# Banded attention: accumulation flags of the score-maximum and value-gathering matmuls, and the order in which key blocks are visited

A Trainium2 kernel in Tile, reviewed for correctness before it was run.

## The reference

~~~python
import numpy as np
import jax
import jax.numpy as jnp
def _softmax(x, axis=-1):
    return jax.nn.softmax(x, axis=axis)
def _gelu(x):
    return jax.nn.gelu(x, approximate=True)
def _silu(x):
    return jax.nn.silu(x)
def _sigmoid(x):
    return jax.nn.sigmoid(x)
def _layernorm(x, axis=-1, eps=1e-05):
    m = jnp.mean(x, axis=axis, keepdims=True)
    v = jnp.var(x, axis=axis, keepdims=True)
    return (x - m) / jnp.sqrt(v + eps)
def _scatter_add(tgt, idx, src, axis=0):
    return tgt.at[idx].add(src)
def _segment_sum(src, seg, n):
    return jax.ops.segment_sum(src, seg, n)
kernel_name = 'mk_xattn_ffn_d1_seqx_r4_750c02'
def setup_inputs(seed: int=0):
    np.random.seed(seed)
    _w = jnp.asarray
    def _rec_inputs():
        import jax
        import jax.numpy as jnp
        _rk = jax.random.key(seed)
        x = 7.22e-05 + 1 * jax.random.normal(jax.random.fold_in(_rk, 1), (16, 128, 512), jnp.float32)
        _lenS = 128 - jax.random.randint(jax.random.fold_in(_rk, 7), (16,), 0, max(1, 128 // 4) + 1, jnp.int32)
        _lenS2 = 128 - jax.random.randint(jax.random.fold_in(_rk, 8), (16,), 0, max(1, 128 // 4) + 1, jnp.int32)
        _ctx_2048P = jax.random.normal(jax.random.fold_in(_rk, 11), (16, 16, 512), jnp.float32)
        _ctx_2048c = jax.random.dirichlet(jax.random.fold_in(_rk, 511), 0.3 * jnp.ones((16,), jnp.float32), (16, 128))
        _ctx_2048t = jnp.einsum('bsk,bkd->bsd', _ctx_2048c, _ctx_2048P)
        _ctx_2048t = _ctx_2048t * jax.lax.rsqrt(jnp.mean(jnp.square(_ctx_2048t)) + 1e-12) * 0.953939
        ctx_2048 = 4.13588e-05 + 0.999923 * (_ctx_2048t + 0.3 * jax.random.normal(jax.random.fold_in(_rk, 611), (16, 128, 512), jnp.float32))
        return (x, ctx_2048)
    x, ctx_2048 = _rec_inputs()
    def _L0_xattn_setup():
        import jax, jax.numpy as jnp
        import numpy as np
        N, E, T, H = (8, 128, 512, 8)
        key = jax.random.key(seed)
        ks = jax.random.split(key, 6)
        s = 1.0 / np.sqrt(E)
        return {'mask': jax.random.normal(ks[0], (N, E, T), jnp.float32), 'encodings': jax.random.normal(ks[1], (N, E, T), jnp.float32), 'w_in': jax.random.normal(ks[2], (3 * E, E), jnp.float32) * s, 'b_in': jnp.zeros((3 * E,), jnp.float32), 'w_out': jax.random.normal(ks[3], (E, E), jnp.float32) * s, 'b_out': jnp.zeros((E,), jnp.float32), 'w_ct': jax.random.normal(ks[4], (E, E), jnp.float32) * s, 'b_ct': jnp.zeros((E,), jnp.float32), 'local_size': 64}
    _L0_xattn_all = _L0_xattn_setup()
    _L0_xattn_in = {k: v for k, v in _L0_xattn_all.items() if k in ('w_in', 'b_in', 'w_out', 'b_out', 'w_ct', 'b_ct')}
    del _L0_xattn_all
    def _L0_ffn_setup():
        import jax, jax.numpy as jnp
        import numpy as np
        TOPK = 2
        NORM_TOPK = True
        SCALE = 1.0
        EPS = 1e-09
        key = jax.random.key(seed)
        ks = jax.random.split(key, 9)
        h, i, E = (512, 256, 16)
        std = 0.02
        return {'x': jax.random.normal(ks[0], (1, 512, h), jnp.float32), 'Wr': jax.random.normal(ks[1], (E, h), jnp.float32) * std, 'bias': jnp.zeros((E,), jnp.float32), 'Wg': jax.random.normal(ks[2], (E, h, i), jnp.float32) * std, 'Wu': jax.random.normal(ks[3], (E, h, i), jnp.float32) * std, 'Wd': jax.random.normal(ks[4], (E, i, h), jnp.float32) * std, 'sWg': jax.random.normal(ks[5], (h, i), jnp.float32) * std, 'sWu': jax.random.normal(ks[6], (h, i), jnp.float32) * std, 'sWd': jax.random.normal(ks[7], (i, h), jnp.float32) * std}
    _L0_ffn_all = _L0_ffn_setup()
    _L0_ffn_in = {k: v for k, v in _L0_ffn_all.items() if k in ('Wr', 'bias', 'Wg', 'Wu', 'Wd', 'sWg', 'sWu', 'sWd')}
    del _L0_ffn_all
    return {'x': x, 'ctx_2048': ctx_2048, 'L0_xattn_w_in': _L0_xattn_in['w_in'], 'L0_xattn_b_in': _L0_xattn_in['b_in'], 'L0_xattn_w_out': _L0_xattn_in['w_out'], 'L0_xattn_b_out': _L0_xattn_in['b_out'], 'L0_xattn_w_ct': _L0_xattn_in['w_ct'], 'L0_xattn_b_ct': _L0_xattn_in['b_ct'], 'L0_ffn_Wr': _L0_ffn_in['Wr'], 'L0_ffn_bias': _L0_ffn_in['bias'], 'L0_ffn_Wg': _L0_ffn_in['Wg'], 'L0_ffn_Wu': _L0_ffn_in['Wu'], 'L0_ffn_Wd': _L0_ffn_in['Wd'], 'L0_ffn_sWg': _L0_ffn_in['sWg'], 'L0_ffn_sWu': _L0_ffn_in['sWu'], 'L0_ffn_sWd': _L0_ffn_in['sWd']}
def reference(x, ctx_2048, L0_xattn_w_in, L0_xattn_b_in, L0_xattn_w_out, L0_xattn_b_out, L0_xattn_w_ct, L0_xattn_b_ct, L0_ffn_Wr, L0_ffn_bias, L0_ffn_Wg, L0_ffn_Wu, L0_ffn_Wd, L0_ffn_sWg, L0_ffn_sWu, L0_ffn_sWd):
    import jax
    import jax.numpy as jnp
    def _L0_xattn_ref(mask, encodings, w_in, b_in, w_out, b_out, w_ct, b_ct, local_size):
        import jax, jax.numpy as jnp
        import numpy as np
        N, E, T, H = (8, 128, 512, 8)
        n, e, t = mask.shape
        d = e // H
        x = jnp.transpose(mask, (0, 2, 1))
        qkv = x @ w_in.T + b_in
        q, k, v = jnp.split(qkv, 3, axis=-1)
        q = q.reshape(n, t, H, d)
        k = k.reshape(n, t, H, d)
        v = v.reshape(n, t, H, d)
        scores = jnp.einsum('bqhd,bkhd->bhqk', q, k) / jnp.sqrt(jnp.asarray(d, q.dtype))
        idx = jnp.arange(t)
        band = jnp.abs(idx[:, None] - idx[None, :]) <= local_size
        neg = jnp.asarray(jnp.finfo(scores.dtype).min, scores.dtype)
        scores = jnp.where(band[None, None], scores, neg)
        attn = jax.nn.softmax(scores, axis=-1)
        o = jnp.einsum('bhqk,bkhd->bqhd', attn, v).reshape(n, t, e)
        o = o @ w_out.T + b_out
        o = jnp.transpose(o, (0, 2, 1))
        y = jax.nn.relu(o) * encodings
        out = jnp.einsum('nit,io->not', y, w_ct) + b_ct[None, :, None]
        return out
    def _L0_ffn_ref(x, Wr, bias, Wg, Wu, Wd, sWg, sWu, sWd):
        import jax, jax.numpy as jnp
        import numpy as np
        TOPK = 2
        NORM_TOPK = True
        SCALE = 1.0
        EPS = 1e-09
        b, s, h = x.shape
        E = Wr.shape[0]
        xt = x.reshape(b * s, h)
        logits = xt @ Wr.T + bias
        probs = jax.nn.softmax(logits, axis=-1)
        topk_val, topk_idx = jax.lax.top_k(probs, TOPK)
        if NORM_TOPK:
            w = topk_val / (jnp.sum(topk_val, axis=-1, keepdims=True) + EPS)
        else:
            w = topk_val
        w = w * SCALE
        g = jnp.einsum('th,ehi->tei', xt, Wg)
        u = jnp.einsum('th,ehi->tei', xt, Wu)
        y = jnp.einsum('tei,eih->teh', jax.nn.silu(g) * u, Wd)
        oh = jax.nn.one_hot(topk_idx, E, dtype=x.dtype)
        routed = jnp.einsum('tke,tk,teh->th', oh, w, y)
        shared = jax.nn.silu(xt @ sWg) * (xt @ sWu) @ sWd
        return (routed + shared).reshape(b, s, h)
    x = x + _L0_xattn_ref(_layernorm(x, axis=-1), ctx_2048, L0_xattn_w_in, L0_xattn_b_in, L0_xattn_w_out, L0_xattn_b_out, L0_xattn_w_ct, L0_xattn_b_ct, 64)
    x = x + _L0_ffn_ref(_layernorm(x, axis=-1), L0_ffn_Wr, L0_ffn_bias, L0_ffn_Wg, L0_ffn_Wu, L0_ffn_Wd, L0_ffn_sWg, L0_ffn_sWu, L0_ffn_sWd)
    return x
_drawn_inputs = setup_inputs
def setup_inputs(seed=0):
    import zlib
    import numpy as np
    out = dict(_drawn_inputs(seed))
    spreads = {'L0_xattn_b_in': (0.0, 0.1),
     'L0_xattn_b_out': (0.0, 0.1),
     'L0_xattn_b_ct': (0.0, 0.1),
     'L0_ffn_bias': (0.0, 0.1)}
    factors = {}
    for name, (base, spread) in spreads.items():
        noise = np.random.default_rng([zlib.crc32(name.encode()), seed]).standard_normal(out[name].shape)
        drawn = base * np.exp(spread * noise) if base else spread * noise
        out[name] = jnp.asarray(drawn.astype(out[name].dtype))
    for name, factor in factors.items():
        out[name] = (out[name] * factor).astype(out[name].dtype)
    return out
~~~

## The kernel before

This version gave wrong values:

~~~text
output 0 (16, 128, 512): relative error 9.186e-02 (under 2e-2 is asked for); farthest at (8, 39, 0): 4.407630920410156 for -0.9609221816062927
~~~

Parts that the change does not touch are left out, as marked.

~~~python
from contextlib import ExitStack
import concourse.bass as bass
import concourse.tile as tile
from concourse import mybir
from concourse.masks import make_identity
from concourse._compat import with_exitstack
F32 = mybir.dt.float32
F32R = mybir.dt.float32r
BF16 = mybir.dt.bfloat16
I32 = mybir.dt.int32
AF = mybir.ActivationFunctionType
ALU = mybir.AluOpType
AX = mybir.AxisListType
PSUM = bass.MemoryType.PSUM
P = 128
BAND = 64
HEADS = 8
TOPK = 2
MASK = -1e30
LN_EPS = 1e-5
W_EPS = 1e-9
CAPACITY = (512, 448, 416, 384, 352, 320, 320, 288, 272, 256, 256, 256, 224, 208, 192, 160)
# ... lines 23 to 43 left out
):
    nc = tc.nc
    V = nc.vector
    N, E, T = x.shape
    assert E == P and T == 4 * P
    D = E // HEADS
    B = BAND
    NB = T // B
    NP = HEADS // 2
    SCALE = 1.0 / D**0.5
    NX, H, I = Wg.shape
    HC, IC = H // P, I // P
    GR = 4
    NG = N // GR
    ROWS = N * P
    WX = H + 4
    CAPS = CAPACITY
    NT = [-(-c // P) for c in CAPS]
    NTM = max(NT)
    FAR = float(1 << 20)
    parts = [(0, 0), (0, 1), (0, 2), (1, 0), (1, 1), (2, 0)]
    NS = len(parts) * D
    const = ctx.enter_context(tc.tile_pool(name="const", bufs=1))
    f2 = ctx.enter_context(tc.tile_pool(name="f2", bufs=2))
    yp = ctx.enter_context(tc.tile_pool(name="yp", bufs=3))
    fp = ctx.enter_context(tc.tile_pool(name="fp", bufs=1))
    early = ctx.enter_context(ExitStack())
    xp = early.enter_context(tc.tile_pool(name="xp", bufs=1))
    wp = early.enter_context(tc.tile_pool(name="wp", bufs=1))
    dr = ctx.enter_context(tc.tile_pool(name="dr", bufs=1, space=bass.MemoryType.DRAM))
    dr2 = ctx.enter_context(tc.tile_pool(name="dr2", bufs=2, space=bass.MemoryType.DRAM))
    xrows = dr.tile([ROWS, WX], F32, tag="xrows", name="xrows")
    def f32(t):
        return t.bitcast(F32)
    acc = [xp.tile([P, T], F32, tag=f"x{n}", name=f"x{n}") for n in range(N)]
    wi = const.tile([P, 3 * E], F32, tag="wi", name="wi")
    wo = const.tile([P, E], F32, tag="wo", name="wo")
    wc = const.tile([P, E], F32, tag="wc", name="wc")
    wr = const.tile([P, HC, NX], F32, tag="wr", name="wr")
    bin_ = const.tile([P, 3], F32, tag="bin", name="bin")
    bo = const.tile([P, 1], F32, tag="bo", name="bo")
    bc = const.tile([P, 1], F32, tag="bc", name="bc")
    rb = const.tile([P, NX], F32, tag="rb", name="rb")
# ... lines 87 to 97 left out
    ident = const.tile([P, P], F32, tag="ident", name="ident")
    make_identity(nc, ident)
    identb = const.tile([P, P], BF16, tag="identb", name="identb")
    V.tensor_copy(identb, ident)
    keep = const.tile([P, 2, B], F32, tag="keep", name="keep")
# ... lines 103 to 113 left out
    hide = const.tile([P, 2, B], BF16, tag="hide", name="hide")
    V.tensor_scalar(hide, keep, -1.0, -MASK, ALU.add, ALU.mult)
    onesb = const.tile([P, 2 * D], F32, tag="onesb", name="onesb")
# ... lines 117 to 119 left out
    rank = const.tile([P, NX], F32, tag="rank", name="rank")
    iota = const.tile([P, NX], F32, tag="iota", name="iota")
# ... lines 122 to 124 left out
    mhalf = const.tile([P, N], F32, tag="mhalf", name="mhalf")
    nc.gpsimd.memset(mhalf, -0.5)
    upper = const.tile([P, P], BF16, tag="upper", name="upper")
# ... lines 128 to 132 left out
    ones = const.tile([P, P], BF16, tag="ones", name="ones")
    nc.gpsimd.memset(ones, 1.0)
    numi = const.tile([P, P], I32, tag="numi", name="numi")
    nc.gpsimd.iota(numi, pattern=[[1, P]], base=0, channel_multiplier=0)
    nums = const.tile([P, P], F32, tag="nums", name="nums")
    V.tensor_copy(nums, numi)
    pidi = const.tile([P, 1], I32, tag="pidi", name="pidi")
    nc.gpsimd.iota(pidi, pattern=[[0, 1]], base=0, channel_multiplier=1)
    pid = const.tile([P, 1], F32, tag="pid", name="pid")
    V.tensor_copy(pid, pidi)
    tok = const.tile([P, N], F32, tag="tok", name="tok")
    tile1 = const.tile([P, TOPK, N], F32, tag="tile1", name="tile1")
    jp = const.tile([P, NTM], F32, tag="jp", name="jp")
# ... lines 146 to 150 left out
    trash = const.tile([P, NTM], F32, tag="trash", name="trash")
    V.tensor_scalar(trash, jp, float(ROWS), None, ALU.add)
    stack = const.tile([2 * NX, NX], F32, tag="stack", name="stack")
    make_identity(nc, stack[0:NX, :])
    nc.sync.dma_start(stack[NX : 2 * NX, :], stack[0:NX, :])
    wr2 = const.tile([P, HC, 2 * NX], F32R, tag="wr2", name="wr2")
    st = const.tile([P, 6], F32, tag="st", name="st")
    mv1 = const.tile([P, N, 2], F32, tag="mv1", name="mv1")
    mv2 = const.tile([P, N, 2], F32, tag="mv2", name="mv2")
    rs1 = const.tile([P, N], F32, tag="rs1", name="rs1")
    rs2 = const.tile([P, N], F32, tag="rs2", name="rs2")
    def stats(src, mv, rs, n):
        s6 = f2.tile([P, 6], F32, tag="st", name="st")
# ... lines 164 to 171 left out
    WN = HC * I
    def load(k, *mats):
        raw = [pool["raw"].tile([P, WN], F32, tag="raw", name=f"raw{k}_{j}") for j in range(3)]
# ... lines 175 to 177 left out
    def split_w(pool, k, raw, engines):
        hi = pool.tile([P, 3 * WN], F32R, tag="whi", name=f"whi{k}")
        lo = pool.tile([P, 3 * WN], F32R, tag="wlo", name=f"wlo{k}")
        for j in range(3):
            s = slice(WN * j, WN * (j + 1))
            nc.scalar.copy(hi[:, s], raw[j])
            engines[j].tensor_tensor(lo[:, s], raw[j], f32(hi[:, s]), ALU.subtract)
        return hi, lo
    def views(w):
        return (
# ... lines 188 to 190 left out
        )
    def turn(px, hi, lo, src, m, cols):
        for c in range(HC):
            nc.tensor.transpose(px[:, c, 0:m], src[0:m, P * c : P * (c + 1)], ident[0:m, 0:m])
        nc.scalar.copy(hi[:, :, cols], px[:, :, 0:m])
        V.tensor_tensor(lo[:, :, cols], px[:, :, 0:m], f32(hi[:, :, cols]), ALU.subtract)
    def up_steps(name, bank, w, x, n, h):
        whi, wlo = views(w[0]), views(w[1])
# ... lines 199 to 208 left out
        for i in range(IC):
            ps = bank(f"g{name}_{i}")
            half(i, 0, ps)
            ht = pool["x"].tile([P, T], F32, tag="h", name=f"h{name}_{i}")
# ... lines 213 to 218 left out
    def new_h(name):
        return (
            pool["x"].tile([P, IC, T], F32R, tag="hhi", name=f"hhi{name}"),
            pool["x"].tile([P, IC, T], F32R, tag="hlo", name=f"hlo{name}"),
        )
    def down(py, w, h, lo, m):
        whi, wlo = views(w[0])[2], views(w[1])[2]
        hhi, hlo = h
        steps = [(a, b, i) for i in range(IC) for a, b in ((hhi, whi), (hhi, wlo), (hlo, whi))]
        for s, (a, b, i) in enumerate(steps):
            nc.tensor.matmul(
                py[0:m, :], a[:, i, lo : lo + m], b[:, i, :],
                start=(s == 0), stop=(s == len(steps) - 1),
            )
    zero = yp.tile([P, H], F32, tag="y", name="zero")
# ... lines 234 to 236 left out
    hot = fp.tile([P, TOPK, N, NX], F32, tag="hot", name="hot")
    place = fp.tile([P, 2, TOPK, N], F32, tag="place", name="place")
    sel = fp.tile([P, N, NX], BF16, tag="sel", name="sel")
    run = fp.tile([P, N + 1, NX], BF16, tag="run", name="run")
    tag4 = fp.tile([P, N, 4], F32, tag="tag4", name="tag4")
    table = fp.tile([P, 2, NX * NTM], F32, tag="table", name="table")
# ... lines 243 to 249 left out
    def route(b, bank, xhi, xlo):
# ... lines 251 to 253 left out
        for c in range(HC):
            nc.tensor.matmul(pl[0 : 2 * NX], wr2[:, c, :], xhi[:, c, :], start=(c == 0), stop=False)
            nc.tensor.matmul(
                pl[0 : 2 * NX], wr2[:, c, :], xlo[:, c, :], start=False, stop=(c == HC - 1)
            )
        lt = pool["x"].tile([2 * NX, GR * P], F32, tag="lt", name=f"lt{b}")
        nc.scalar.copy(lt, pl[0 : 2 * NX])
        pt = bank(f"pt{b}")[:, 0 : GR * NX].rearrange("p (n e) -> p n e", n=GR)
        for i in range(GR):
            nc.tensor.matmul(pt[:, i, :], lt[:, P * i : P * (i + 1)], stack, start=True, stop=True)
        def wide(name, dt=F32):
            return f2.tile(S3, dt, tag=name, name=f"{name}{b}")
        def thin(name, dt=F32):
            return f2.tile([P, GR], dt, tag=name, name=f"{name}{b}")
        lg, pb, key, tmp = wide("lg"), wide("pb"), thin("key"), wide("tmp")
        val = [thin("val0"), thin("val1")]
        tot = thin("tot")
        rankb = over(rank, S3, 1)
        V.tensor_tensor(lg, pt, over(rb, S3, 1), ALU.add)
        V.tensor_reduce(tot, lg, AX.X, ALU.max)
        V.tensor_tensor(lg, lg, over(tot, S3, 2), ALU.subtract)
        nc.scalar.activation(pb, lg, AF.Exp)
        V.tensor_reduce(tot, pb, AX.X, ALU.add)
        V.reciprocal(tot, tot)
        V.tensor_tensor(pb, pb, over(tot, S3, 2), ALU.mult)
        for k in range(TOPK):
            V.tensor_reduce(val[k], pb, AX.X, ALU.max)
            V.tensor_tensor(tmp, pb, over(val[k], S3, 2), ALU.is_equal)
            V.tensor_tensor(tmp, tmp, rankb, ALU.mult)
            V.tensor_reduce(key, tmp, AX.X, ALU.max)
            V.tensor_tensor(hot[:, k, g0, :], rankb, over(key, S3, 2), ALU.is_equal)
            if k == 0:
                V.tensor_scalar(tag4[:, g0, 1], key, -1.0, float(NX), ALU.mult, ALU.add)
                V.scalar_tensor_tensor(pb, hot[:, 0, g0, :], -2.0, pb, ALU.mult, ALU.add)
        V.tensor_tensor(tot, val[0], val[1], ALU.add)
        V.tensor_scalar(tot, tot, W_EPS, None, ALU.add)
        V.reciprocal(tot, tot)
        for k in range(TOPK):
            V.tensor_tensor(tag4[:, g0, 2 + k], val[k], tot, ALU.mult)
        V.tensor_copy(tag4[:, g0, 0], tok[:, g0])
        nc.sync.dma_start(
            xrows[P * GR * b : P * GR * (b + 1), H:].rearrange("(n p) w -> p n w", p=P),
            tag4[:, g0, :],
        )
        V.tensor_tensor(sel[:, g0, :], hot[:, 0, g0, :], hot[:, 1, g0, :], ALU.add)
        for n in range(GR * b, GR * (b + 1)):
            nc.gpsimd.tensor_tensor(run[:, n + 1, :], run[:, n, :], sel[:, n, :], ALU.add)
    def list_tokens(b, bank):
        g0 = slice(GR * b, GR * (b + 1))
        S3 = [P, GR, NX]
        pp = bank(f"pp{b}")[:, 0 : GR * NX].rearrange("p (n e) -> p n e", n=GR)
        nc.tensor.matmul(pp, upper, sel[:, g0, :], start=True, stop=False)
        nc.tensor.matmul(pp, ones, run[:, g0, :], start=False, stop=True)
        tmp = f2.tile(S3, F32, tag="tmp", name=f"tmpp{b}")
        pos = f2.tile([P, TOPK, GR], F32, tag="pos", name=f"pos{b}")
        posi = f2.tile([P, TOPK, GR], I32, tag="posi", name=f"posi{b}")
        pari = f2.tile([P, 2, TOPK, GR], I32, tag="pari", name=f"pari{b}")
        for k in range(TOPK):
            V.tensor_tensor(tmp, hot[:, k, g0, :], pp, ALU.mult)
            V.tensor_reduce(pos[:, k, :], tmp, AX.X, ALU.add)
        V.tensor_copy(posi, pos)
        V.tensor_scalar(pari[:, 0], posi, 7, None, ALU.logical_shift_right)
        V.tensor_scalar(pari[:, 1], posi, P - 1, None, ALU.bitwise_and)
        for j in range(2):
            V.tensor_copy(place[:, j, :, g0], pari[:, j])
        row1 = pool["x"].tile([P, TOPK, GR, P], BF16, tag="row1", name=f"row1_{b}")
        til1 = f2.tile([P, TOPK, GR, NTM], F32, tag="til1", name=f"til1_{b}")
        both = pool["x"].tile([P, TOPK, GR, 2, NX * NTM], BF16, tag="both", name=f"both{b}")
        one = pool["x"].tile([P, GR, NX, NTM], F32, tag="one", name=f"one{b}")
        for k in range(TOPK):
            V.tensor_tensor(
                row1[:, k], over(nums, [P, GR, P], 1), over(place[:, 1, k, g0], [P, GR, P], 2),
                ALU.is_equal,
            )
            V.tensor_tensor(
                til1[:, k], over(iota[:, 0:NTM], [P, GR, NTM], 1),
                over(place[:, 0, k, g0], [P, GR, NTM], 2), ALU.is_equal,
            )
            V.tensor_tensor(
                one,
                hot[:, k, g0, :].rearrange("p n (e o) -> p n e o", o=1).to_broadcast([P, GR, NX, NTM]),
                til1[:, k].rearrange("p n (o j) -> p n o j", o=1).to_broadcast([P, GR, NX, NTM]),
                ALU.mult,
            )
            flat = one.rearrange("p n e j -> p n (e j)")
            V.tensor_tensor(
                both[:, k, :, 0, :], flat, over(tile1[:, k, g0], [P, GR, NX * NTM], 2), ALU.mult
            )
            V.tensor_scalar(both[:, k, :, 1, :], flat, pid, None, ALU.mult)
        ptab = bank(f"tab{b}")[:, 0 : 2 * NX * NTM]
        for s in range(TOPK * GR):
            nc.tensor.matmul(
                ptab, row1.rearrange("p k n r -> p (k n) r")[:, s, :],
                both.rearrange("p k n t c -> p (k n) (t c)")[:, s, :],
                start=(s == 0), stop=(s == TOPK * GR - 1),
            )
        flat = table.rearrange("p t c -> p (t c)")
        if b == 0:
            V.tensor_copy(flat, ptab)
        else:
            V.tensor_tensor(flat, ptab, flat, ALU.add)
    with tc.tile_pool(name="raw0", bufs=3) as pool["raw"]:
        sw = split_w(
            wp, "s",
            load(
                "s", sWg.rearrange("(c p) i -> p c i", p=P), sWu.rearrange("(c p) i -> p c i", p=P),
                sWd.rearrange("(c p) h -> p c h", p=P),
            ),
            (nc.gpsimd,) * 3,
        )
    with tc.tile_pool(name="ax", bufs=1) as pool["x"], tc.tile_pool(name="sk", bufs=1) as sk, tc.tile_pool(name="a1", bufs=1) as a1, tc.tile_pool(
        name="a2", bufs=2
    ) as a2, tc.tile_pool(name="a3", bufs=3) as a3, tc.tile_pool(
        name="ps_s", bufs=4, space=PSUM
    ) as ps_s, tc.tile_pool(name="ps_o", bufs=1, space=PSUM) as ps_o, tc.tile_pool(
        name="ps_m", bufs=2, space=PSUM
    ) as ps_m:
        NST = 3
        qst = [sk.tile([P, HEADS, T], BF16, tag=f"q{i}", name=f"qst{i}") for i in range(NST)]
        kst = [sk.tile([P, HEADS, T], BF16, tag=f"k{i}", name=f"kst{i}") for i in range(NST)]
        vbs = [sk.tile([P, NB, NP, 2 * D], F32, tag=f"v{i}", name=f"vb{i}") for i in range(2)]
        for t in kst:
            nc.gpsimd.memset(t[NS : NS + 2], 1.0)
        for t in vbs:
            nc.gpsimd.memset(t, 0.0)
        def bank(name):
            return ps_m.tile([P, T], F32, tag="m", name=name)
        V.tensor_copy(wr2[:, :, 0:NX], wr)
        V.tensor_tensor(wr2[:, :, NX:], wr, f32(wr2[:, :, 0:NX]), ALU.subtract)
        bo2 = const.tile([P, 1], F32, tag="bo2", name="bo2")
        pb = bank("pb")[:, 0:1]
        nc.tensor.matmul(pb, wo, bin_[:, 2:3], start=True, stop=True)
        V.tensor_tensor(bo2, pb, bo, ALU.add)
        live = {}
        def norm1(n):
            xn = a3.tile([P, T], F32, tag="xn", name=f"xn{n}")
            stats(acc[n], mv1, rs1, n)
            normalise(xn, acc[n], mv1, rs1, n)
            live["xn", n] = xn
        def split3(n, which):
            xn = live["xn", n]
            ps = bank(f"p{which}{n}")
            nc.tensor.matmul(ps, wi[:, E * which : E * (which + 1)], xn, start=True, stop=True)
            b3 = a1.tile([P, 3, T], BF16, tag=f"b{which}", name=f"b{which}_{n}")
            r = a1.tile([P, T], F32, tag=f"r{which}", name=f"r{which}_{n}")
            bias = bin_[:, which : which + 1]
            nc.scalar.activation(b3[:, 0], ps, AF.Identity, bias=bias)
            V.scalar_tensor_tensor(r, ps, bias, b3[:, 0], ALU.add, ALU.subtract)
            nc.scalar.copy(b3[:, 1], r)
            V.tensor_tensor(b3[:, 2], r, b3[:, 1], ALU.subtract)
            sp = dr2.tile([3, D, HEADS * T], BF16, tag=f"sp{which}", name=f"sp{which}_{n}")
            nc.sync.dma_start(
                sp.rearrange("r d (h t) -> (d h) r t", h=HEADS), b3
            )
            dst = (qst, kst)[which][n % NST].rearrange("p h t -> p (h t)")
            if which == 0:
                for r, (lo, m) in enumerate(((0, 3), (3, 2), (5, 1))):
                    src = sp[r : r + 1].to_broadcast([m, D, HEADS * T]) if m > 1 else sp[r : r + 1]
                    nc.sync.dma_start(dst[D * lo : D * (lo + m)], src)
            else:
                for lo, m in ((0, 3), (3, 2), (5, 1)):
                    nc.sync.dma_start(
                        dst[D * lo : D * (lo + m)], sp[0:m].rearrange("r d f -> (r d) f")
                    )
        def values(n):
            xn = live.pop(("xn", n))
            pv = bank(f"pv{n}").rearrange("p (b c) -> p b c", b=NB)
            wv = wi[:, 2 * E :].rearrange("p (j g d) -> p g j d", g=2, d=D)
            for b in range(NB):
                for g in range(2):
                    nc.tensor.matmul(
                        pv[B * g : B * (g + 1), b, :], xn[:, B * b : B * (b + 1)], wv[:, g],
                        start=True, stop=True,
                    )
            vb = vbs[n % 2]
            for g in range(2):
                rows = slice(B * g, B * (g + 1))
                nc.scalar.copy(
                    vb[rows, :, :, D * g : D * (g + 1)],
                    pv[rows].rearrange("p b (j d) -> p b j d", d=D),
                )
        def window(b):
            return (B if b == 0 else 0), (2 * B if b == NB - 1 else 3 * B)
        def maxima(n, b, u):
            if (b, u) == (0, 0):
                live["mx", n] = a2.tile([P, NP, NB], F32, tag="mx", name=f"mx{n}")
            mx = live["mx", n]
            lo, hi = window(b)
            k0 = B * (b - 1)
            ps = ps_s.tile([P, 2, 3 * B], F32, tag="s", name=f"s{n}_{b}_{u}")
            q, k = qst[n % NST], kst[n % NST]
            for i in range(2):
                for g in range(2):
                    h = NP * g + 2 * u + i
                    nc.tensor.matmul(
                        ps[B * g : B * (g + 1), i, lo:hi], q[0:NS, h, B * b : B * (b + 1)],
                        k[0:NS, h, k0 + lo : k0 + hi], start=True, stop=False,
                        skip_group_check=True,
                    )
            sides = [s for s in range(2) if not (s == 0 and b == 0) and not (s == 1 and b == NB - 1)]
            for s in sides:
                nc.tensor.matmul(
                    ps[:, :, 2 * B * s : 2 * B * s + B], identb,
                    hide[:, s : s + 1, :].to_broadcast([P, 2, B]), start=False, stop=True,
                    skip_group_check=True,
                )
            V.tensor_reduce(mx[:, 2 * u : 2 * u + 2, b], ps[:, :, lo:hi], AX.X, ALU.max)
        def push(n):
            mx = live.pop(("mx", n))
            pm = bank(f"pm{n}")[0 : NB * NP, 0:P]
            nc.tensor.transpose(pm, mx.rearrange("p j b -> p (j b)"), ident)
            mb = a2.tile([NB * NP, 2, P], BF16, tag="mb", name=f"mb{n}")
            V.tensor_scalar(mb[:, 0], pm, -1.0, None, ALU.mult)
            V.scalar_tensor_tensor(mb[:, 1], pm, -1.0, mb[:, 0], ALU.mult, ALU.subtract)
            for i in range(2):
                for g in range(2):
                    nc.sync.dma_start(
                        qst[n % NST][NS + i : NS + i + 1, NP * g : NP * (g + 1), :].rearrange(
                            "o j (b q) -> o (j b) q", q=B
                        ),
                        mb[:, i, B * g : B * (g + 1)],
                    )
        ORDER = [0, 3, 6, 1, 2, 4, 5, 7]
        def weigh(n, b):
            lo, hi = window(b)
            q0 = B * (b - 1)
            q, k = qst[n % NST], kst[n % NST]
            pt = a3.tile([P, NP, 3 * B], F32, tag="pt", name=f"pt{n}_{b}")
            for u in range(2):
                ps = ps_s.tile([P, 2, 3 * B], F32, tag="s", name=f"t{n}_{b}_{u}")
                for i in range(2):
                    for g in range(2):
                        h = NP * g + 2 * u + i
                        nc.tensor.matmul(
                            ps[B * g : B * (g + 1), i, lo:hi],
                            k[0 : NS + 2, h, B * b : B * (b + 1)],
                            q[0 : NS + 2, h, q0 + lo : q0 + hi], start=True, stop=True,
                        )
                nc.scalar.activation(
                    pt[:, 2 * u : 2 * u + 2, lo:hi], ps[:, :, lo:hi], AF.Exp, scale=SCALE
                )
            for s in range(2):
                if (s == 0 and b == 0) or (s == 1 and b == NB - 1):
                    continue
                side = pt[:, :, 2 * B * s : 2 * B * s + B]
                nc.gpsimd.tensor_tensor(
                    side, side, keep[:, s : s + 1, :].to_broadcast([P, NP, B]), ALU.mult
                )
            live["pt", n, b] = pt
        def gather_values(n, b):
            if b == ORDER[0]:
                live["o", n] = ps_o.tile([P, T], F32, tag="o", name=f"o{n}")
                live["z", n] = ps_o.tile([P, T], F32, tag="z", name=f"z{n}")
            lo, hi = window(b)
            q0 = B * (b - 1)
            pt = live.pop(("pt", n, b))
            vb = vbs[n % 2]
            for what in "oz":
                ps = live[what, n]
                for j in range(NP):
                    nc.tensor.matmul(
                        ps[2 * D * j : 2 * D * (j + 1), q0 + lo : q0 + hi],
                        vb[:, b, j, :] if what == "o" else onesb, pt[:, j, lo:hi],
                        start=b in ORDER[:3], stop=b == ORDER[-1], skip_group_check=True,
                    )
        def normal(n):
            rec = a2.tile([P, T], F32, tag="rec", name=f"rec{n}")
            nc.scalar.activation(rec, live.pop(("z", n)), AF.Ln)
            nc.scalar.activation(rec, rec, AF.Exp, scale=-1.0)
            oT = rec
            V.tensor_tensor(oT, live.pop(("o", n)), rec, ALU.mult)
            ec = a1.tile([P, T], F32, tag="ec", name=f"ec{n}")
            nc.sync.dma_start(ec, enc[n])
            live["oT", n], live["ec", n] = oT, ec
        def gate(n):
            pz = bank(f"pz{n}")
            nc.tensor.matmul(pz, wo, live.pop(("oT", n)), start=True, stop=True)
            y = a2.tile([P, T], F32, tag="yg", name=f"yg{n}")
            nc.scalar.activation(y, pz, AF.Relu, bias=bo2)
            V.tensor_tensor(y, y, live.pop(("ec", n)), ALU.mult)
            live["y", n] = y
        def residual(n):
            pc = bank(f"pc{n}")
            nc.tensor.matmul(pc, wc, live.pop(("y", n)), start=True, stop=True)
            V.scalar_tensor_tensor(acc[n], pc, bc, acc[n], ALU.add, ALU.add)
            stats(acc[n], mv2, rs2, n)
        def norm2(n):
            i, b = n % GR, n // GR
            if i == 0:
                live["xt", b] = (
                    pool["x"].tile([P, HC, GR * P], F32R, tag="xhi", name=f"xhi{b}"),
                    pool["x"].tile([P, HC, GR * P], F32R, tag="xlo", name=f"xlo{b}"),
                )
            xr = a2.tile([P, H], F32, tag="xr", name=f"xr{n}")
            normalise(xr, acc[n], mv2, rs2, n)
            nc.sync.dma_start(xrows[P * n : P * (n + 1), 0:H], xr)
            px = bank(f"px{n}").rearrange("p (c m) -> p c m", c=HC)
            turn(px, *live["xt", b], xr, P, slice(P * i, P * (i + 1)))
        def shared(b):
            h = new_h(f"s{b}")
            up_steps(f"s{b}", bank, sw, live.pop(("xt", b)), GR * P, h)
            for m in range(GR):
                n = GR * b + m
                py = bank(f"ys{n}")
                down(py, sw, h, P * m, P)
                ys = yp.tile([P, H], F32, tag="y", name=f"ysb{n}")
                V.tensor_tensor(ys, py, acc[n], ALU.add)
                nc.sync.dma_start(out[P * n : P * (n + 1), :], ys)
        for t in range(-2, N + 2):
            todo = []
            def put(at, fn, *args):
                todo.append((at, len(todo), fn, args))
            n = t + 2
            if 0 <= n < N:
                put(0.02, norm1, n)
                put(0.15, split3, n, 0)
                put(0.30, split3, n, 1)
            n = t + 1
            if 0 <= n < N:
                for b in range(NB):
                    for u in range(2):
                        put(0.60 * (2 * b + u) / (2 * NB) + 0.04, maxima, n, b, u)
                put(0.70, push, n)
                put(0.55, values, n)
            for i, b in enumerate(ORDER):
                if 0 <= t < N:
                    put(i / NB, weigh, t, b)
                j = i + 2
                n = t - j // NB + 0
                m = t if j < NB else t
                if 0 <= t < N and i < NB - 2:
                    put(j / NB + 0.001, gather_values, t, b)
                if 0 <= t - 1 < N and i >= NB - 2:
                    put(j / NB - 1 + 0.001, gather_values, t - 1, b)
            n = t - 1
            if 0 <= n < N:
                put(0.17, normal, n)
                put(0.36, gate, n)
                put(0.52, residual, n)
                put(0.75, norm2, n)
                if n % GR == GR - 1:
                    xt = ("xt", n // GR)
                    put(0.90, lambda b: route(b, bank, *live["xt", b]), n // GR)
            n = t - 2
            if 0 <= n < N and n % GR == GR - 1:
                put(0.30, list_tokens, n // GR, bank)
                put(0.60, shared, n // GR)
            for at, _, fn, args in sorted(todo, key=lambda e: e[:2]):
                fn(*args)
    early.close()
    ep = ctx.enter_context(tc.tile_pool(name="ep", bufs=1))
    pool["x"] = ctx.enter_context(tc.tile_pool(name="ex", bufs=2))
    pool["raw"] = ctx.enter_context(tc.tile_pool(name="raw", bufs=4))
    we = ctx.enter_context(tc.tile_pool(name="we", bufs=2))
    ps_x = ctx.enter_context(tc.tile_pool(name="ps_x", bufs=2, space=PSUM))
    ps_g = ctx.enter_context(tc.tile_pool(name="ps_g", bufs=4, space=PSUM))
    ps_y = ctx.enter_context(tc.tile_pool(name="ps_y", bufs=2, space=PSUM))
    def bank_g(name):
        return ps_g.tile([P, T], F32, tag="g", name=name)
    def bank_x(name):
        return ps_x.tile([P, HC, P], F32, tag="x", name=name)
    def bank_y(name):
        return ps_y.tile([P, H], F32, tag="y", name=name)
    SQ = [P, NX, NX]
    def ew(name, dt=F32, shape=None):
        return ep.tile(shape or [P, NX], dt, tag=name, name=name)
    pc = bank_y("pc")[:, 0:NX]
    nc.tensor.matmul(pc, ones, run[:, N, :], start=True, stop=True)
    cnt, ckey, before, order, crank = (ew(k) for k in ("cnt", "ckey", "before", "order", "crank"))
    orderi = ew("orderi", I32)
    big, hotr = ew("big", shape=SQ), ew("hotr", shape=SQ)
    V.tensor_copy(cnt, pc)
    V.scalar_tensor_tensor(ckey, cnt, float(NX), rank, ALU.mult, ALU.add)
    V.tensor_tensor(big, over(ckey, SQ, 1), over(ckey, SQ, 2), ALU.is_gt)
    V.tensor_reduce(before, big, AX.X, ALU.add)
    V.tensor_tensor(big, over(before, SQ, 1), over(iota, SQ, 2), ALU.is_equal)
    def ranked(dst, src):
        V.tensor_tensor(hotr, big, over(src, SQ, 1), ALU.mult)
        V.tensor_reduce(dst, hotr, AX.X, ALU.add)
    ranked(order, iota)
    V.tensor_copy(orderi, order)
    ranked(crank, cnt)
    S3 = [P, NX, NTM]
    ids, tab = ew("ids", shape=[P, NX * NTM]), ew("tab", shape=S3)
    pick = ew("pick", shape=[P, NX, NTM, NX])
    vm, tr, gi = ew("vm", shape=S3), ew("tr", shape=S3), ew("gi", I32, S3)
    V.scalar_tensor_tensor(ids, table[:, 0], float(P), table[:, 1], ALU.mult, ALU.add)
    S4 = [P, NX, NTM, NX]
    for j in range(NTM):
        V.tensor_tensor(
            pick[:, :, j, :], big, over(ids.rearrange("p (e j) -> p j e", j=NTM)[:, j, :], SQ, 1),
            ALU.mult,
        )
    V.tensor_reduce(tab, pick, AX.X, ALU.add)
    V.tensor_tensor(vm, over(jp, S3, 1), over(crank, S3, 2), ALU.is_lt)
    V.tensor_scalar(tab, tab, -float(P) - FAR, None, ALU.add)
    V.tensor_tensor(tab, tab, vm, ALU.mult)
    V.tensor_scalar(gi, tab, FAR, None, ALU.add)
    V.tensor_scalar(tr, vm, -1.0, 1.0, ALU.mult, ALU.add)
    V.tensor_tensor(tr, tr, over(trash, S3, 1), ALU.mult)
    NBUF = 3
    xgs = [ew(f"xgs{i}", shape=[P, NTM, WX]) for i in range(NBUF)]
    for t in xgs:
        nc.gpsimd.memset(t, 0.0)
    def fetch(dst, index):
        nc.gpsimd.indirect_dma_start(
            out=dst, out_offset=None, in_=xrows,
            in_offset=bass.IndirectOffsetOnAxis(ap=index, axis=0),
            bounds_check=ROWS - 1, oob_is_err=False,
        )
    def tile_rows(r):
        return [(j, min(P, CAPS[r] - P * j)) for j in range(NT[r])]
    def gather(r):
        t = xgs[r % NBUF]
        for j, m in tile_rows(r):
            fetch(t[0:m, j, :], gi[0:m, r, j : j + 1])
        return t
    def tags(name, t, nt, er, vmr, trr):
        w = f2.tile([P, NTM], F32, tag="w", name=f"w{name}")
        w2 = f2.tile([P, NTM], F32, tag="w2", name=f"w2{name}")
        ti = f2.tile([P, NTM], I32, tag="ti", name=f"ti{name}")
        s = slice(0, nt)
        V.scalar_tensor_tensor(w[:, s], t[:, s, H + 1], er, t[:, s, H + 2], ALU.is_equal, ALU.mult)
        V.scalar_tensor_tensor(w2[:, s], t[:, s, H + 1], er, t[:, s, H + 3], ALU.not_equal, ALU.mult)
        V.tensor_tensor(w[:, s], w[:, s], w2[:, s], ALU.add)
        V.tensor_tensor(w[:, s], w[:, s], vmr, ALU.mult)
        V.tensor_tensor(w2[:, s], t[:, s, H], vmr, ALU.mult)
        V.tensor_tensor(ti[:, s], w2[:, s], trr, ALU.add)
        return w, ti
    def new_x(name):
        return (
            pool["x"].tile([P, HC, T], F32R, tag="xhi", name=f"xhi{name}"),
            pool["x"].tile([P, HC, T], F32R, tag="xlo", name=f"xlo{name}"),
        )
    def turn_all(r, t):
        x2 = new_x(f"r{r}")
        for j, m in tile_rows(r):
            turn(bank_x(f"px{r}_{j}"), *x2, t[:, j, :], m, slice(P * j, P * j + m))
        return x2
    def add_rows(y, index):
        return nc.gpsimd.indirect_dma_start(
            out=out, out_offset=bass.IndirectOffsetOnAxis(ap=index, axis=0),
            in_=y, in_offset=None, compute_op=ALU.add,
        )
    def finish_down(r, w, h, tg):
        wt, ti = tg
        for j, m in tile_rows(r):
            py = bank_y(f"y{r}_{j}")
            down(py, w, h, P * j, m)
            y = yp.tile([P, H], F32, tag="y", name=f"yr{r}_{j}")
            nc.scalar.activation(y[0:m, :], py[0:m, :], AF.Copy, scale=wt[0:m, j : j + 1])
            add = add_rows(y[0:m, :], ti[0:m, j : j + 1])
# ... lines 706 to 718 left out
    SPLITTERS = (nc.vector, nc.vector, nc.gpsimd)
# ... lines 720 to 742 left out
    NJ = ROWS // P
    S = [P, NX, NJ]
# ... lines 745 to 773 left out
    def dot(name, a, b):
        o = f2.tile([P, 1], F32, tag=name, name=name)
        m = f2.tile([P, NX], F32, tag=name + "m", name=name + "m")
# ... lines 777 to 779 left out
    def col(name, dt=F32):
        return f2.tile([P, 1], dt, tag=name, name=name)
    with tc.For_i(0, total, 1):
        m1 = f2.tile([P, NX], F32, tag="m1", name="m1")
        m2 = f2.tile([P, NX], F32, tag="m2", name="m2")
# ... lines 785 to 801 left out
        for k in range(TOPK):
            mine = f2.tile([P, N], F32, tag="mine", name=f"mine{k}")
            here = f2.tile([P, N], F32, tag="here", name=f"here{k}")
# ... lines 805 to 808 left out
            two = f2.tile([P, N, 2], BF16, tag="two", name=f"two{k}")
            V.tensor_tensor(two[:, :, 0], mine, tile1[:, k], ALU.mult)
            V.tensor_scalar(two[:, :, 1], mine, pid, None, ALU.mult)
            for g in range(NG):
                row1 = pool["x"].tile([P, GR, P], BF16, tag="row1", name=f"rowo{k}_{g}")
# ... lines 814 to 822 left out
        idt = f2.tile([P, 2], F32, tag="idt", name="idt")
# ... lines 824 to 840 left out
        y = yp.tile([P, H], F32, tag="y", name="yo")
# ... lines 842 to 845 left out
def kernel(**inputs):
# ... lines 847 to 872 left out
    }
    nc = bacc.Bacc("TRN2", target_bir_lowering=False, num_devices=1)
    arrays, args = {}, []
    for name, v in laid.items():
        v = np.ascontiguousarray(v)
        arrays[f"in_{name}_dram"] = v
        args.append(
            nc.dram_tensor(
# ... lines 881 to 883 left out
    args.append(nc.dram_tensor("out_0_dram", (n * e + trash_rows(), t), F32, kind="ExternalOutput").ap())
# ... lines 885 to 889 left out
~~~

## The change

The change makes each PSUM bank of the banded attention open its accumulation once per partition quadrant. In `maxima` only the first head pair raises `start`, so the mask matmul adds onto both head pairs. In `gather_values` the key blocks run in natural order and only block 0 raises `start`. Later blocks overwrite the columns they reach first and add to the columns an earlier block already wrote.

~~~diff
--- before.py
+++ after.py
@@ -446,9 +446,9 @@
                 for g in range(2):
                     h = NP * g + 2 * u + i
                     nc.tensor.matmul(
                         ps[B * g : B * (g + 1), i, lo:hi], q[0:NS, h, B * b : B * (b + 1)],
-                        k[0:NS, h, k0 + lo : k0 + hi], start=True, stop=False,
+                        k[0:NS, h, k0 + lo : k0 + hi], start=(i == 0), stop=False,
                         skip_group_check=True,
                     )
             sides = [s for s in range(2) if not (s == 0 and b == 0) and not (s == 1 and b == NB - 1)]
             for s in sides:
@@ -472,9 +472,9 @@
                             "o j (b q) -> o (j b) q", q=B
                         ),
                         mb[:, i, B * g : B * (g + 1)],
                     )
-        ORDER = [0, 3, 6, 1, 2, 4, 5, 7]
+        ORDER = list(range(NB))
         def weigh(n, b):
             lo, hi = window(b)
             q0 = B * (b - 1)
             q, k = qst[n % NST], kst[n % NST]
@@ -513,9 +513,9 @@
                 for j in range(NP):
                     nc.tensor.matmul(
                         ps[2 * D * j : 2 * D * (j + 1), q0 + lo : q0 + hi],
                         vb[:, b, j, :] if what == "o" else onesb, pt[:, j, lo:hi],
-                        start=b in ORDER[:3], stop=b == ORDER[-1], skip_group_check=True,
+                        start=b == ORDER[0], stop=b == ORDER[-1], skip_group_check=True,
                     )
         def normal(n):
             rec = a2.tile([P, T], F32, tag="rec", name=f"rec{n}")
             nc.scalar.activation(rec, live.pop(("z", n)), AF.Ln)
~~~

## The check

The check is the build for the chip, then a run in the instruction-level simulator with its race detector on. The run must end, and the outputs must be finite and agree with the reference within bounds. The ways it can end:

A. it passes
B. a data race: two accesses to the same memory (SBUF, PSUM or DRAM) that nothing orders, a PSUM bank conflict among them
C. a semaphore race: a wait that different increments can meet, or an increment or clear that is not ordered with a wait and can change what the wait sees
D. deadlock or hang: instructions wait on each other for ever, whether the build finds the cycle, the simulator stops, or the run times out
E. NaN or inf turns up in an output or on the way
F. wrong values: finite, but they differ from the reference by more than the check allows
G. a read of memory that was never written or still holds another tile's data, or an access out of bounds
H. the build refuses the kernel: no space, an operand or instruction that the hardware rules do not allow, or a check of the builder such as low-precision accumulation
I. the chip stops the program with an error

## The review, before the run

**What the old version did wrong.** The Trainium skill's PSUM page says that a starting matmul clears the written-bits of the whole 2 KiB bank in every quadrant it writes, leaving the data in place. With `ORDER = [0, 3, 6, ...]`, the starts of blocks 3 and 6 cleared the bits of block 0's columns 0:128 and block 3's columns 128:320. Blocks 1, 2 and 4 then overwrote those columns, so the contributions of key blocks 0 and 3 vanished from both `o` and `z`. Token 0 may attend only to keys 0 to 64, so it kept key 64 alone. The reported farthest point (8, 39, 0) has t = 0, which fits.

**`gather_values` now.** `o` and `z` are [128, 512] fp32, one bank each, from `ps_o` with `bufs=1` and two tags. Output `ps[2 * D * j : 2 * D * (j + 1), ...]` with D = 16 is exactly one quadrant per `j`, so the four starts at b = 0 do not clear each other.
- Columns are b=0: 0:128, b=1: 0:192, b=2: 64:256, b=3: 128:320, b=4: 192:384, b=5: 256:448, b=6: 320:512, b=7: 384:512.
- Each block from 1 to 6 adds on columns already written and overwrites its last 64, whose bits are clear. Block 7 only adds. All 512 columns are covered, and each gets all of its two or three key blocks.
- Each block overlaps its predecessor's columns, so write-after-write dependences keep the chain in order on the tensor engine.

**`maxima` now.** The tile is [128, 2, 192] fp32, 1536 bytes in one bank. The i=0 matmuls start for g=0 (quadrants 0 and 1) and g=1 (quadrants 2 and 3). The i=1 matmuls write other columns with clear bits, so they overwrite.
- The `hide` matmul then finds set bits for both `i` and adds. Its columns lie inside `lo:hi` for b=0 (128:192) and b=7 (0:64).
- The i=0 and i=1 columns are disjoint, so their order rests on same-bank serialization within the tensor and on program order. Both need the same `qst` and `kst` DMAs, which fill every head, so neither is ready earlier.
- A wrong maximum would mostly cancel in the softmax anyway.

**Buffers and schedule.** The new `ORDER` only renames blocks; the positions in the trip stay the same.
- `pt` has three slots. `weigh` of step i+2 at (i+2)/8 is followed by `gather_values` of step i at +0.001, so at most three are live.
- Steps 6 and 7 of tile t-1 are gathered at 0.001 and 0.126, `normal` reads at 0.17, and the next `o` and `z` are first written at 0.251. One slot each suffices.
- `vbs[n % 2]` is refilled at 0.55, after the last gather of tile n-2 at 0.126.
- `qst` and `kst` have three buffers for split, maxima and weigh of t+2, t+1 and t.
- PSUM is 4 + 2 + 2 = 8 banks, unchanged.

**Other groups.** `weigh` uses start and stop on every matmul, so cleared bits do no harm. `route`'s `pt` likewise holds only single matmuls. `pp`, `ptab`, `pl` and `down` each keep one group on one region.

**NaN and numerics.** Every column of `z` is written before `Ln`, and it contains the maximum's term near 1. `hide` is finite at -1e30, and the identity's zeros give no NaN. The split products and fp32 matmuls are untouched.

**Build.** **Group check.** Starting no group on columns 128:512 or on i=1 could offend a group check, but both sites carry `skip_group_check=True`.

**Least trust.** The mixed overwrite-and-add inside one matmul of `gather_values` depends on written-bits being tracked per column and cleared per quadrant. The documented rule supports it. The other doubt is an FFN error hidden under the old 9.2e-2, since the omitted lines cannot be checked. The earlier run did get through the build and simulation to a value comparison, and the t = 0 location points at attention.

Chances: A 0.88, B 0.02, C 0.01, D 0.01, E 0.01, F 0.05, G 0.01, H 0.01, I 0.00.

Forecast: A

## The result

The version passed the check.

## Why

The version before failed with `relative error 9.186e-02`, and the version after passes. The diff has three hunks, all about accumulation flags or block order, so the cause of the old error lies among them.

**`gather_values`, the old loss.** Tiles `o` and `z` are each [128, 512] fp32, one PSUM bank. The Trainium skill's PSUM page says that a starting matmul clears the written-bits of the whole bank in the quadrants it writes, and that a later non-starting matmul overwrites where the bit is clear.
- The old blocks 0, 3 and 6 all started, in that order. After block 6 only columns 320:512 had set bits.
- Block 1 then overwrote 0:192, block 2 overwrote 192:256 and block 4 overwrote 256:320.
- Key block 0 (0:128) and key block 3 (128:320) were lost from both sums. Token 0 kept only key 64, which fits the farthest point at t = 0.

**`gather_values`, now.** `start=b == ORDER[0]` leaves one start per quadrant, because `ps[2 * D * j : 2 * D * (j + 1), ...]` with D = 16 is exactly 32 partitions.
- The block ranges are 0:128, 0:192, 64:256, 128:320, 192:384, 256:448, 320:512 and 384:512.
- Each of blocks 1 to 6 adds on the columns already written and overwrites its last 64. Block 7 only adds.
- Each block overlaps the one before it, and the framework serializes accesses to one bank of a tensor, so the chain keeps its order.

**`maxima`, now.** The tile is 1536 bytes in one bank. `start=(i == 0)` starts g = 0 on quadrants 0 and 1, and g = 1 on quadrants 2 and 3. The i = 1 matmuls find clear bits and overwrite. The `hide` matmul finds set bits for both `i` and adds. Before, the i = 1 start cleared the i = 0 bits, so `hide` replaced the side scores of i = 0 instead of masking them. That error mostly cancels, because the same `pt` feeds `o` and `z`.

**Slots.** The new `ORDER` renames blocks without moving any step in the trip.
- At most three `pt` tiles are live, against `bufs=3`.
- `normal` at 0.17 reads `o` and `z` before the next first write at 0.251.
- `values` refills `vbs[n % 2]` at 0.55, after the last gather of tile t-1 at 0.126.

**Small slips that would make the sums or the maxima wrong on a chip (not run).**
- Natural order with `start=b in ORDER[:3]` kept: block 1 would overwrite block 0, and block 2's start would clear the bits again.
- No start on block 0: on a chip the sums would add onto whatever the previous tile left with set bits.
- Heads of 8 channels, if an output start at partition 16 were taken at all: two values of `j` would share a quadrant and its written-bits. In each later block the second would then add onto old contents in the columns whose bits the first had just set.
- A non-starting i = 1 matmul issued ahead of its i = 0 partner would add onto the slot's earlier contents wherever their bits are still set. On a chip the maximum would be wrong, an error that mostly cancels as above.

**What the evidence does not settle.** No run applies one hunk without the others. By the counts above the single start in `gather_values` carries most of the gain. By the same rule the old order with a single start should also sum correctly (not run), as long as block 0 stays ahead of blocks 3 and 6, whose columns it does not overlap. Natural order adds the overlap between neighbours. The pass gives no error figure, so the remaining margin under 2e-2 is unknown.

## On a chip

No chip run is shown. The clear-per-bank-and-quadrant rule that the fix relies on is described as measured on trn2 by the Trainium skill's PSUM page, and the outputs here fill whole quadrants, so the per-quadrant bit setting reaches no partition that a matmul leaves out. The accuracy of `Exp` and `Ln` from the chip's tables, and its effect on the top-2 choice, stays open, and nothing shown settles it.

## The review in hindsight

The forecast was right. The deciding step was listing the column range of every block and applying the clear rule both to the old order and to the new one. That explained the old failure down to token 0 and showed that each column now receives all its key blocks.

Two points were thinner than they could be. The review says what the new `maxima` flags do but never states what the old ones did: `hide` overwrote the side scores of i = 0. Its line "A wrong maximum would mostly cancel in the softmax anyway" is true but gives no reason; the reason is that `pt` feeds both `o` and `z`.

It also did not ask whether the reordering was needed once there was a single start. By its own column list the sums did not need it. What natural order adds is the overlap of neighbours, which the review names as what keeps the chain in order and which blocks 0, 3 and 6 lack. This does not affect the verdict.

Its remaining doubt, an FFN error hidden under the old figure, was fair to keep with lines left out. The pass closes it for this check.

## What to carry to other kernels

When several matmul groups share a PSUM bank, list for each one its columns, its 32-partition quadrants and its start flag, then walk the written-bits in issue order and check what holds that order. While any group in a bank and quadrant still has additions to come, no other matmul there should start; such a start silently turns a neighbour's next addition into an overwrite. Within one bank and quadrant, sums that must stay apart need disjoint columns, since disjoint partitions of one quadrant share their bits. A flag such as `skip_group_check=True` is a reason to do this count by hand. In the version before, which carried that flag at both sites, the fault showed only as wrong values.
